# A change to a kernel

A Trainium2 kernel in raw Bass. Each change is traced through the code before it is run; then its result is given, and at the end why.

## The inputs

From the reference program:

~~~python
kernel_name = 'mk_gnn_ffn_d2_gnn_r8_33c9d3'
~~~

The reference program's inputs, by name, type and shape:

~~~text
x: float32 [6250, 256]
src: int32 [106250]
dst: int32 [106250]
L0_gnn_W1: float32 [256, 256]
L0_gnn_b1: float32 [256]
L0_gnn_W2: float32 [256, 256]
L0_gnn_b2: float32 [256]
L0_gnn_prelu_a: float32 []
L0_ffn_W_ih: float32 [1024, 256]
L0_ffn_W_hh: float32 [1024, 256]
L0_ffn_b_ih: float32 [1024]
L0_ffn_b_hh: float32 [1024]
L0_ffn_W_lin: float32 [2, 256]
L0_ffn_b_lin: float32 [2]
L0_ffn_fw_att: float32 [1, 256]
L0_ffn_bw_att: float32 [1, 256]
L1_gnn_W: float32 [8, 256, 32]
L1_gnn_a: float32 [8, 64]
L1_ffn_router_w1: float32 [256, 128]
L1_ffn_router_b1: float32 [128]
L1_ffn_router_w2: float32 [128, 6]
L1_ffn_router_b2: float32 [6]
L1_ffn_expert_w1: float32 [6, 256, 256]
L1_ffn_expert_b1: float32 [6, 256]
L1_ffn_expert_w2: float32 [6, 256, 256]
L1_ffn_expert_b2: float32 [6, 256]
L1_ffn_expert_w3: float32 [6, 256, 256]
L1_ffn_expert_b3: float32 [6, 256]
~~~

## The kernel

This version passes the check below. Parts that the changes do not touch are left out, as marked.

~~~python
from contextlib import ExitStack
import concourse.bass as bass
from concourse import mybir
F32 = mybir.dt.float32
I32 = mybir.dt.int32
ALU = mybir.AluOpType
ACT = mybir.ActivationFunctionType
AX = mybir.AxisListType
P = 128
N = 6250
D = 256
NB = 49
NP_ = NB * P
BG = 7
# ... lines 15 to 17 left out
TIT = 16
JT = 8
NIT = 52
# ... lines 21 to 24 left out
C = 125
L = 50
BIG = 1.0e30
SETTLED = 4.0e-6
NEXP = 6
HC = BC // 2
T2 = 256
RW = D + 2
# ... lines 33 to 38 stand in the diff
class Mem:
    semaphores = []
    def __init__(self, nc, ctx):
        self.nc, self.ctx = nc, ctx
    def sb(self, name, shape, dt=F32):
# ... lines 44 to 46 left out
    def sem(self, name):
        Mem.semaphores.append(self.nc.alloc_semaphore(name=name))
        return Mem.semaphores[-1]
# ... lines 50 to 55 left out
def stage_constants(nc, cst, io):
    with ExitStack() as ctx:
# ... lines 58 to 62 left out
        own_i, own_p = m.sb("c_own_i", [P, 1], I32), cst["own_p"]
# ... lines 64 to 72 left out
        def _(sp):
            sp.dma_start(dst_i[:], io["dstT"]).then_inc(loaded, 16)
            for name, view in cst["loads"]:
                sp.dma_start(cst[name][:], view).then_inc(loaded, 16)
            sp.wait_ge(loaded, 16 * (1 + len(cst["loads"])))
# ... lines 78 to 90 left out
        def _(dve):
# ... lines 92 to 95 left out
            dve.wait_ge(loaded, 16 * (1 + len(cst["loads"])))
            dve.tensor_copy(cst["first"][:, 0, :], dst_i[0:1, :]).then_inc(v, 1)
            dve.tensor_copy(cst["first"][:, 1, 0:NJ], dst_i[0:1, :].rearrange("p (g k) -> p g k", k=JT)[:, :, 0:1]
# ... lines 99 to 104 left out
            dve.tensor_tensor(cst["rel"][:, 1, 0:NT].rearrange("p (g k) -> p g k", k=JT),
                              dst_f[:].rearrange("p (g k) -> p g k", k=JT),
                              ps[:, 2, 0:NJ].unsqueeze(2).to_broadcast([P, NJ, JT]), ALU.subtract).then_inc(v, 1)
            dve.tensor_tensor(span[:, 0:NJ - 1], heads[:, 1:NJ], heads[:, 0:NJ - 1], ALU.subtract).then_inc(v, 1)
            dve.tensor_scalar(span[:, NJ - 1:NJ], heads[:, NJ - 1:NJ], -1.0, float(NP_ - 1), ALU.mult, ALU.add
# ... lines 110 to 113 left out
            dve.tensor_scalar(cst["wide"][:, 0:1], span[:, NJ:NJ + 1], float(P), None, ALU.is_ge).then_inc(v, 1)
            dve.tensor_scalar(cst["wide"][:, 1:2], span[:, NJ:NJ + 1], float(P), None, ALU.is_lt).then_inc(v, 1)
            dve.tensor_scalar(is_wide[:, 0:1], span[:, NJ:NJ + 1], float(P), None, ALU.is_ge).then_inc(v, 1)
            dve.tensor_scalar(is_wide[:, 1:2], span[:, NJ:NJ + 1], float(P), None, ALU.is_lt).then_inc(v, 1)
            dve.tensor_scalar(fixed[:], cst["iota"][0:1, 0:NJ], float(NB), float(P), ALU.min, ALU.mult).then_inc(v, 1)
            dve.tensor_copy(own_p[:], own_i[:]).then_inc(v, 1)
            dve.tensor_scalar(cst["by_tile"][:], cst["iota"][0:1, 0:REG // T2], float(T2), None, ALU.mult
# ... lines 121 to 129 left out
            dve.tensor_scalar(cst["sel"][:, 1:NJ], apart[:, 1:NJ], own_p[:, 0:1], None, ALU.is_equal).then_inc(v, 1)
# ... lines 131 to 144 left out
def stage_row_pass(nc, cst, name, kind, table, to, degrees=None, w=None, bias=None, own=None, acc=None):
    G4 = 8
    RT = 2 * TIT
    RG = RT // JT
# ... lines 149 to 151 left out
    turns = kind != "edge"
    firsts_of = {"edge": 0, "mid": 2, "last": 2}[kind]
    with ExitStack() as ctx:
# ... lines 155 to 165 left out
        if kind == "mid":
# ... lines 167 to 172 left out
        if kind == "last":
            at_node = [m.sb(f"{name}_at_node{b}", [P, 2, D]) for b in range(2)]
            row = [m.sb(f"{name}_row{b}", [P, D]) for b in range(2)]
# ... lines 176 to 186 left out
        issue = m.sem(f"{name}_issue")
# ... lines 188 to 191 left out
        per_store = 32 if degrees is not None and kind == "edge" else 16
        NV = {"edge": 2, "mid": 4, "last": 10}[kind]
        def windows(eng_type, at, n):
            return nc.values_load_multi_w_load_instructions(cst["window"][0:1, bass.ds(at, n)], engines=[eng_type],
                                                            min_val=0, max_val=NP_)[1]
        @block.sync
        def _(sp):
            sp.sem_inc(stored, 2 * per_store)
            if kind == "last":
                first = windows(mybir.EngineType.SP, 0, 2)
                for b in range(2):
                    for c in range(2):
                        sp.dma_start(at_node[b][:, c, :], own[c][bass.ds(first[b], P), :]).then_inc(node_in[b], 16)
            def round_of(i, last):
                first = windows(mybir.EngineType.SP, RG * i, RG if last else RG + firsts_of)
                for u in range(RG):
                    g, b = RG * i + u, u % 2
                    if kind == "edge":
                        sp.wait_ge(scaled, g + 3)
                    if kind == "mid":
                        sp.wait_ge(made_out, g + 3)
                    if kind == "last":
# ... lines 214 to 216 left out
                    sp.dma_start(to[bass.ds(first[u], P), :], frm[:]).then_inc(stored, 16)
                    if per_store == 32:
                        sp.dma_start(degrees[bass.ds(first[u], P), :], raw[b][:, D:D + 1]).then_inc(stored, 16)
# ... lines 220 to 228 left out
        def _(pool):
            for t in range(NT):
                if t % G4 == 0:
                    pool.wait_ge(summed, t + G4)
                    pool.sem_inc(issue, 1)
# ... lines 234 to 237 left out
        def _(act):
# ... lines 239 to 241 left out
            if kind == "mid":
                act.dma_start(by_block[:], degrees[0:NP_, :].rearrange("(b p) o -> b (p o)", p=P)).then_inc(deg_in, 16)
# ... lines 244 to 247 left out
            with act.Fori(0, ROUNDS) as i:
                if kind == "last":
                    first = windows(mybir.EngineType.Activation, RG * i, RG)
                for u in range(RG):
# ... lines 252 to 256 left out
                    act.sem_inc(issue, 1)
# ... lines 258 to 261 left out
                    if turns:
# ... lines 263 to 267 left out
                        act.sem_inc(issue, 1)
                        put = turned_x[b][:] if kind == "mid" else acc[:, 0:2, bass.ds(first[u], P)]
                        act.activation(put, psT[b][:, 0:D].rearrange("p (k n) -> p k n", k=2), ACT.Copy
                                       ).then_inc(turned_out, 1)
                    if kind == "mid":
                        act.wait_ge(made, g + 3)
                        act.wait_ge(stored, 16 * g + 16)
                        act.sem_inc(issue, 1)
# ... lines 276 to 279 left out
        def _(dve):
            dve.sem_inc(scaled, 2)
            def count_starts():
# ... lines 283 to 285 left out
                dve.tensor_scalar(none[:], deg[:], 0.0, float(EP), ALU.is_equal, ALU.mult).then_inc(deg_v, 1)
# ... lines 287 to 299 left out
                def link(ins):
                    at[0] += 1
                    ins.then_inc(v, 1)
                    dve.wait_ge(v, NV * g + at[0])
# ... lines 304 to 347 left out
            def one_group(g, u):
# ... lines 349 to 351 left out
                dve.tensor_copy(sel[:, u % OG, 0:1], cst["sel"][:, bass.ds(g, 1)]).then_inc(onehot_ready, 1)
# ... lines 353 to 371 left out
            def tiles_alone():
                if kind == "mid":
                    count_starts()
                dve.memset(acc[:], 0.0).then_inc(alone_added, 4)
                with dve.Fori(0, NT // 4) as i:
                    first = nc.values_load_multi_w_load_instructions(
# ... lines 378 to 389 left out
                with dve.Fori(0, NJ // 4) as i:
                    first = windows(mybir.EngineType.DVE, 4 * i, 4)
                    for u in range(4):
                        g = 4 * i + u
                        dve.wait_ge(raw_ready, g + 3)
                        dve.tensor_copy(window[u % 2][:], acc[:, :, bass.ds(first[u], P)]).then_inc(copied, 1)
# ... lines 396 to 483 left out
def stage_over_sums(nc, cst, io, acc):
    with ExitStack() as ctx:
# ... lines 486 to 507 left out
        def _(dve):
            dve.tensor_scalar(acc[:, 2, :], acc[:, 2, :], 1e-16, None, ALU.add).then_inc(v, 1)
            dve.wait_ge(v, 1)
            dve.reciprocal(acc[:, 2, :], acc[:, 2, :]).then_inc(v, 1)
# ... lines 512 to 522 left out
def stage_nodes(nc, cst, name, make, steps, loads=(), norm=True, keep=None, keep_row=False, hT=None, proj=None,
                outs=(), rows_too=None):
    turns = proj is not None
    with ExitStack() as ctx:
        m = Mem(nc, ctx)
        bufs = [[m.sb(f"{name}_in{i}{u}", [P, BG, D]) for i in range(len(loads))] for u in range(2)]
        pre = [m.sb(f"{name}_pre{u}", [P, BG, D]) for u in range(2)]
        row = [m.sb(f"{name}_row{u}", [P, BG, D]) for u in range(2)] if norm else pre
        tmp = m.sb(f"{name}_tmp", [P, BG, D])
# ... lines 532 to 539 left out
        psH = None
        if hT is not None:
            hfix = [m.sb(f"{name}_hfix{u}", [P, 2, BC]) for u in range(2)]
            psH = m.ps(f"{name}_psH", [P, 4, 512])
# ... lines 544 to 553 left out
        no = len(outs)
# ... lines 555 to 561 left out
        def _(sp):
# ... lines 563 to 566 left out
            def body(g, u, n):
                store_keep(g, u, n)
                if proj is not None:
                    sp.wait_ge(prod_out, BG * g + BG + 1)
                    for dram, a, b in outs:
                        sp.dma_start(batch(dram, g), y[u][:, :, a:b]).then_inc(stored[u], 16)
            def store_keep(g, u, n):
                if keep is not None:
                    sp.wait_ge(v, V0 + nv * g + (nv if keep_row else steps))
                    sp.dma_start(batch(keep, g), (row if keep_row else pre)[u][:]).then_inc(kept[u], 16)
                if rows_too is not None:
                    sp.wait_ge(v, V0 + nv * g + nv)
                    sp.dma_start(batch(rows_too, g), row[u][:]).then_inc(rows_kept[u], 16)
# ... lines 580 to 589 left out
        def _(pool):
            def body(g, u, n):
                pool.wait_ge(v, nv * g + nv)
                pool.sem_inc(loading, 1)
                for i, src in enumerate(loads):
                    pool.dma_start(bufs[u][i][:], batch(src, g)).then_inc(loaded[u], 16)
# ... lines 596 to 598 left out
        def _(dve):
            dve.sem_inc(v, V0)
            def body(g, u, n):
                at = [0]
                def link(ins):
                    at[0] += 1
                    ins.then_inc(v, 1)
                    dve.wait_ge(v, V0 + nv * g + at[0])
                if loads:
                    dve.wait_ge(loaded[u], 16 * len(loads) * n + 16 * len(loads))
# ... lines 609 to 634 left out
        def _(act):
            act.sem_inc(turn_out, 1)
            act.sem_inc(prod_out, 1)
            def fix(g, u):
                act.wait_ge(hturned, g + 1)
                act.activation(hfix[u][:], hT[:, 0:2, bass.ds(g * BC, BC)], ACT.Copy).then_inc(hfixed, 1)
# ... lines 641 to 701 left out
def stage_load(nc, name, pairs):
    with ExitStack() as ctx:
# ... lines 704 to 706 left out
        def _(sp):
            for to, view in pairs:
                sp.dma_start(to if isinstance(to, bass.AP) else to[:], view).then_inc(done, 16)
# ... lines 710 to 742 left out
def stage_sweeps(nc, cst, mem, name, sweeps, skip=0, unless=None, blanks=None):
# ... lines 744 to 746 left out
    with ExitStack() as ctx:
# ... lines 748 to 765 left out
        if blanks is not None:
            blank, everywhere = blanks
            written = m.sem(f"{name}_written")
            @block.sync
            def _(sp):
                for n in range(everywhere.shape[0]):
                    sp.dma_start(everywhere[n], blank[:]).then_inc(written, 16)
# ... lines 773 to 780 left out
        def _(pe):
            def from_inputs(step, u):
                for half in range(2):
                    for q, gate in enumerate(GATES):
                        col = gate * D + half * P
                        for kk in range(2):
                            pe.matmul(ps[u][half][:, q * C:(q + 1) * C], wih[:, kk, col:col + P],
                                      xs[:, kk, bass.ds(step, 1), :].rearrange("p a c -> p (a c)"),
                                      start=(q == 0 and kk == 0), stop=False, skip_group_check=True)
            def program():
                with pe.Fori(0, sweeps) as w:
                    with pe.Fori(0, LS // 2) as r:
# ... lines 793 to 811 left out
        def _(act):
            def program():
                with act.Fori(0, sweeps) as w:
                    with act.Fori(0, LS // 2) as r:
                        for u in range(2):
                            s = w * LS + 2 * r + u
                            for k in range(2):
                                act.wait_ge(gates[k], s + 1)
                                for q in (0, 1, 3, 2):
                                    to = qc[:, k, 0:C] if q == 3 else gs[:, k, q * C:(q + 1) * C]
                                    act.activation(to, ps[u][k][:, q * C:(q + 1) * C],
# ... lines 823 to 829 left out
        def _(pool):
            def program():
# ... lines 832 to 834 left out
                with pool.Fori(0, sweeps) as w:
                    with pool.Fori(0, LS) as s:
                        for k in range(2):
                            pool.wait_ge(h_ready[k], w * (LS + 1) + s + 2)
                            pool.tensor_copy(hs[:, k, bass.ds(s + skip, 1), :].rearrange("p a c -> p (a c)"), h[:, k, :]
# ... lines 840 to 842 left out
        def _(dve):
            def program():
                with dve.Fori(0, sweeps) as w:
# ... lines 846 to 850 left out
                    with dve.Fori(0, LS // 2) as r:
# ... lines 852 to 884 left out
def stage_gated_sums(nc, cst, io, hist):
    TC = 500
    NC_ = 13
    with ExitStack() as ctx:
# ... lines 889 to 892 left out
        w, inc = m.sb("gw", [P, 2, NP_]), m.sb("inc", [P, 2, NP_])
# ... lines 894 to 902 left out
        def _(sp):
            for to, frm in ((wl, io["W_lin"]), (bl, io["b_lin"].to_broadcast([P, 2])), (fw, io["fw"]), (bw, io["bw"])):
                sp.dma_start(to[:], frm).then_inc(w_in, 16)
# ... lines 906 to 917 left out
        def _(dve):
# ... lines 919 to 925 left out
            for i, (a, b) in enumerate(cols):
# ... lines 927 to 933 left out
                dve.tensor_tensor(w[:, :, a:b], hist[:, :, a:b], gate[:, 0:n].unsqueeze(1).to_broadcast([P, 2, n]),
                                  ALU.mult).then_inc(v, 1)
                dve.wait_ge(v, 5 * i + 3)
                for k in range(2):
                    first = 0.0 if i == 0 else inc[:, k, a - 1:a]
                    dve.tensor_tensor_scan(inc[:, k, a:b], one[:, 0:n], w[:, k, a:b], first, ALU.mult, ALU.add
# ... lines 940 to 942 left out
            def link(ins):
                at[0] += 1
                ins.then_inc(v, 1)
                dve.wait_ge(v, at[0])
# ... lines 947 to 956 left out
def stage_blank(nc, cst, blank, hist):
    with ExitStack() as ctx:
        done = Mem(nc, ctx).sem("bl_done")
        block = ctx.enter_context(nc.Block())
        @block.vector
        def _(dve):
            dve.memset(hist[:, :, N:NP_], 0.0).then_inc(done, 1)
            dve.memset(blank[:], 0.0).then_inc(done, 1)
            dve.wait_ge(done, 2)
            for r in range(blank.shape[1]):
                dve.tensor_scalar(blank[:, r, D + 1:D + 2], cst["own_p"][:], float(NP_ + (r % 2) * P), None, ALU.add
                                  ).then_inc(done, 1)
            dve.wait_ge(done, 2 + blank.shape[1])
def stage_head_scores(nc, cst, io, proj):
    with ExitStack() as ctx:
        m = Mem(nc, ctx)
        wt, at = m.sb("hs_wt", [D // H8, H8, D]), m.sb("hs_at", [D // H8, 2, H8])
        ps = m.ps("hs_ps", [P, 2, 2 * H8])
# ... lines 975 to 996 left out
def stage_own_scores(nc, cst, io, s_seg, lines):
    R = 4
    with ExitStack() as ctx:
# ... lines 1000 to 1004 left out
        cut = [m.sb(f"ow_cut{c}", [P, CE]) for c in range(2)]
# ... lines 1006 to 1008 left out
        run, carry, init = m.sb("ow_run", [1, P]), m.sb("ow_carry", [1, P]), m.sb("ow_init", [P, 1])
# ... lines 1010 to 1014 left out
        issue, loaded, scattered = m.sem("ow_issue"), m.sem("ow_loaded"), m.sem("ow_scattered")
# ... lines 1016 to 1018 left out
        def _(sp):
# ... lines 1020 to 1027 left out
            with sp.Fori(0, NIT // R - 1) as r:
                for u in range(R):
                    sp.wait_ge(turned, R * r + u + R + 1)
                    sp.dma_start(ga[u][:], runs[bass.ds(R * r + R + u, 1)].rearrange("a p j h -> (a p) j h")
                                 ).then_inc(own_in[u], 16)
            sp.wait_ge(node_in, 16 * TIT)
            to = lines[:, 0:3 * P].rearrange("(j i h) (c e) -> j c h i e", i=NIT, h=H8, c=3)
# ... lines 1035 to 1038 left out
            for c, (frm, step) in enumerate(((top, DONE), (cut[0], CUTS), (cut[1], CUTS))):
                sp.wait_ge(v, step)
                for j in range(TIT):
                    sp.dma_start(to[j, c], frm[j * H8:(j + 1) * H8, :].rearrange("h (i e) -> h i e", e=P)
# ... lines 1043 to 1045 left out
        def _(pool):
            pool.wait_ge(loaded, 16)
            for b in range(NB):
                pool.indirect_dma_start(cst["runs"], bass.IndirectOffsetOnAxis(cst["start"][:, b:b + 1], 0),
# ... lines 1050 to 1052 left out
        def _(pe):
            pe.sem_inc(turned, R)
            with pe.Fori(0, NIT // R) as r:
# ... lines 1056 to 1066 left out
        def _(act):
            act.sem_inc(copied, R)
            with act.Fori(0, NIT // R) as r:
                for u in range(R):
                    act.wait_ge(turned, R * r + u + R + 1)
                    act.sem_inc(issue, 1)
                    act.activation(own[:, bass.ds((R * r + u) * P, P)], ps[u][:], ACT.Copy).then_inc(copied, 1)
# ... lines 1074 to 1076 left out
            def link(ins):
                at[0] += 1
                ins.then_inc(v, 1)
                dve.wait_ge(v, at[0])
# ... lines 1081 to 1108 left out
def stage_attention(nc, cst, io, table, lines, acc):
# ... lines 1110 to 1112 left out
    with ExitStack() as ctx:
        m = Mem(nc, ctx)
        rows = m.sb("at_rows", [P, RB * TIT, W])
        ids = [m.sb(f"at_ids{i}", [P, TIT], I32) for i in range(2)]
# ... lines 1117 to 1119 left out
        line, run = m.sb("at_line", [1, 2, P]), m.sb("at_run", [1, P])
# ... lines 1121 to 1143 left out
        summed, added = m.sem("at_summed"), m.sem("at_added")
        forth_done = m.sem("at_forth_done")
        faded = m.sem("at_faded")
        issue = m.sem("at_issue")
# ... lines 1148 to 1175 left out
        def _(pool):
            with pool.Fori(0, NIT // RB) as r:
                for u in range(RB):
                    pool.wait_ge(ids_in[u % 2], 32 * r + 16 * (u // 2) + 16)
                    for t in range(TIT):
                        if t % G4 == 0:
                            pool.wait_ge(summed, AHEAD * r + TIT * u + t + G4)
                            pool.sem_inc(issue, 1)
# ... lines 1184 to 1187 left out
        def _(act):
            def prepare(n, u, step):
                if step == 5:
                    act.wait_ge(rows_in[u], 4 * TIT * (n - u) + 16 * TIT)
                    act.wait_ge(pe_turned, TURNS * n + 1)
                    act.sem_inc(issue, 1)
# ... lines 1194 to 1209 left out
            def group(n, u, left):
                act.wait_ge(ex_ready, n + 2)
                for t in range(TIT):
                    if t % G4 == 0:
                        act.wait_ge(summed, TIT * n + t + AHEAD - G4)
                        act.sem_inc(issue, 1)
# ... lines 1216 to 1224 left out
        def _(dve):
            dve.memset(acc[:], 0.0).then_inc(added, 2)
# ... lines 1227 to 1231 left out
            def prepare(n, b, step):
                at = [{7: 0, 9: ENDS[0], 11: CARRIES[0], 13: ENDS[1], 15: CARRIES[1]}.get(step, 0)]
                def mark(ins):
                    at[0] += 1
                    ins.then_inc(v, 1)
                def link(ins):
                    mark(ins)
                    dve.wait_ge(v, NV * n + at[0] + 2)
# ... lines 1240 to 1287 left out
            def program(joint):
# ... lines 1289 to 1303 left out
                def group(n, u, left):
                    for t in range(TIT):
# ... lines 1306 to 1310 left out
                        if t % (4 * joint) == 0:
                            _, first = nc.values_load_multi_w_load_instructions(
# ... lines 1313 to 1317 left out
                        if t == joint - 1:
                            dve.wait_ge(ex_ready, n + 2)
                            dve.wait_ge(added, (TIT // joint) * n + 2)
                            a = acc[:, :, bass.ds(first[0], 1)]
                            dve.tensor_tensor(a, a, factor[:, u, :].unsqueeze(2), ALU.mult).then_inc(faded, 1)
                        if t % joint == joint - 1:
                            g = t // joint
                            dve.wait_ge(summed, TIT * n + t + AHEAD + 1)
                            dve.wait_ge(added, (TIT // joint) * n + g + 2)
                            dve.wait_ge(faded, n + 1)
                            a = acc[:, :, bass.ds(first[g % 4], P)]
                            dve.tensor_tensor(a, a, part[g % 2][:, :, 0:P], ALU.add).then_inc(added, 1)
# ... lines 1330 to 1332 left out
        def _(pe):
# ... lines 1334 to 1357 left out
            def program(joint):
# ... lines 1359 to 1362 left out
                def group(n, u, left):
                    for t in range(TIT):
# ... lines 1365 to 1372 left out
                        if t % joint == 0:
                            pe.wait_ge(added, (TIT // joint) * n + g + 1)
# ... lines 1375 to 1387 left out
def stage_route(nc, cst, io, f_d, xs_d, plan, weights):
    with ExitStack() as ctx:
        m = Mem(nc, ctx)
        f = [[m.sb(f"ro_f{u}{k}", [P, BG, RW]) for k in range(2)] for u in range(2)]
        rw1, rb1, rw2, rb2 = m.sb("rw1", [P, 2, P]), m.sb("rb1", [P, 1]), m.sb("rw2", [P, NEXP]), m.sb("rb2", [1, NEXP])
        fT, rh = m.sb("ro_fT", [P, 2, BC]), m.sb("ro_rh", [P, BC])
        lg, pr, oh1, oh2, key, both, place = (m.sb(f"ro_{n}", [P, BG, NEXP])
                                              for n in ("lg", "pr", "oh1", "oh2", "key", "both", "place"))
        s = [m.sb(f"ro_s{i}", [P, BG, 1]) for i in range(8)]
        base, taken = m.sb("ro_base", [P, NEXP]), m.sb("ro_taken", [P, BG + 1, NEXP])
        token = m.sb("ro_token", [P, BG])
        pos_f = m.sb("ro_pos_f", [P, BG, 2])
        pos = [m.sb(f"ro_pos{u}", [P, BG, 2], I32) for u in range(2)]
        more, nt, upto = m.sb("ro_more", [1, NEXP, REG // T2]), m.sb("ro_nt", [1, NEXP]), m.sb("ro_upto", [1, NEXP])
        past, past_nt = m.sb("ro_past", [1, STEPS + 2, NEXP]), m.sb("ro_past_nt", [1, STEPS + 2, NEXP])
        expert, tile, row = (m.sb(f"ro_{n}", [1, STEPS + 2]) for n in ("expert", "tile", "row"))
        psT = [m.ps(f"ro_psT{i}", [P, 512]) for i in range(2)]
        psh = [m.ps(f"ro_psh{i}", [P, 512]) for i in range(2)]
        psl, psc = m.ps("ro_psl", [P, 512]), m.ps("ro_psc", [P, 2, BG * NEXP])
# ... lines 1407 to 1417 left out
        def _(sp):
            for to, frm in ((rw1, rows2(io["rw1"])), (rb1, io["rb1"]), (rw2, io["rw2"]), (rb2, io["rb2"])):
                sp.dma_start(to[:], frm).then_inc(w_in, 16)
            for g in range(NG):
                if g >= 2:
                    sp.wait_ge(scattered[g % 2], 32 * BG * (g // 2))
                for k in range(2):
                    sp.dma_start(f[g % 2][k][:, :, 0:D], blocks_of(f_d)[g]).then_inc(f_in[g % 2], 16)
                if g == 1:
                    for to, frm in weights:
                        sp.dma_start(to, frm).then_inc(experts_in, 16)
# ... lines 1429 to 1432 left out
        def _(pool):
            for g in range(NG):
                pool.wait_ge(placed, g + 1)
                for b in range(BG):
                    for k in range(2):
                        pool.indirect_dma_start(xs_d, bass.IndirectOffsetOnAxis(pos[g % 2][:, b, k:k + 1], 0),
# ... lines 1439 to 1462 left out
        def _(pe):
            pe.wait_ge(w_in, 64)
            for g in range(NG):
# ... lines 1466 to 1486 left out
                for b in range(BG):
                    pe.matmul(psl[:, b * NEXP:(b + 1) * NEXP], rh[:, b * P:(b + 1) * P], rw2[:], start=True, stop=False)
                    ins = pe.matmul(psl[:, b * NEXP:(b + 1) * NEXP], cst["ones"][0:1, :], rb2[:], start=False, stop=True)
# ... lines 1490 to 1497 left out
        def _(dve):
            dve.tensor_scalar(base[:], cst["iota"][:, 0:NEXP], float(REG), None, ALU.mult).then_inc(v, 1)
            iota = cst["iota"][:, 0:NEXP].unsqueeze(1).to_broadcast([P, BG, NEXP])
            def wide(t):
                return t[:].to_broadcast([P, BG, NEXP])
            for g in range(NG):
                u = g % 2
                at = [0]
                def mark(ins):
                    at[0] += 1
                    ins.then_inc(v, 1)
                def link(ins):
                    mark(ins)
                    dve.wait_ge(v, NV * g + at[0] + 1)
                def pick(first, val, oh):
# ... lines 1513 to 1515 left out
                    link(dve.tensor_reduce(first[:], key[:], AX.X, ALU.min))
                    link(dve.tensor_tensor(oh[:], iota, wide(first), ALU.is_equal))
                dve.wait_ge(lgs, g + 1)
                link(dve.tensor_copy(lg[:], psl[:, 0:BG * NEXP].rearrange("p (b e) -> p b e", b=BG)))
# ... lines 1520 to 1530 left out
                mark(dve.tensor_scalar(token[:], cst["iota"][:, g * BG:(g + 1) * BG], float(P), cst["own_p"][:, 0:1],
# ... lines 1532 to 1536 left out
                mark(dve.tensor_copy(taken[:, 0, :], base[:] if g == 0 else taken[:, BG, :]))
                assert at[0] == PICKED, at[0]
                dve.wait_ge(expd, 2 * g + 2)
                link(dve.tensor_scalar(s[0][:], s[5][:], 1.0, None, ALU.add))
                link(dve.reciprocal(s[0][:], s[0][:]))
# ... lines 1542 to 1549 stand in the diff
                    link(dve.tensor_tensor(taken[:, b + 1, :], taken[:, b, :], total[:, b, :], ALU.add))
                link(dve.tensor_tensor(place[:], taken[:, 0:BG, :], psc[:, 0, :].rearrange("p (b e) -> p b e", b=BG),
                                       ALU.add))
                for k, oh in enumerate((oh1, oh2)):
                    link(dve.tensor_tensor(key[:], oh[:], place[:], ALU.mult))
# ... lines 1555 to 1557 left out
                mark(dve.tensor_copy(s[7][:], s[0][:]))
# ... lines 1559 to 1563 left out
            def step(ins):
                at[0] += 1
                ins.then_inc(planned, 1)
                dve.wait_ge(planned, at[0])
            S2 = STEPS + 2
            step(dve.tensor_tensor(upto[:], taken[0:1, BG, :], base[0:1, :], ALU.subtract))
            step(dve.tensor_tensor(more[:], upto[:].unsqueeze(2).to_broadcast([1, NEXP, REG // T2]),
                                   cst["by_tile"][0:1, 0:REG // T2].unsqueeze(1).to_broadcast([1, NEXP, REG // T2]),
                                   ALU.is_gt))
            step(dve.tensor_reduce(nt[:].unsqueeze(2), more[:], AX.X, ALU.add))
            step(dve.tensor_tensor_scan(upto[:], cst["ones"][0:1, 0:NEXP], nt[:], 0.0, ALU.mult, ALU.add))
            steps = cst["iota"][0:1, 0:S2]
            step(dve.tensor_tensor(past[:], steps.unsqueeze(2).to_broadcast([1, S2, NEXP]),
                                   upto[:].unsqueeze(1).to_broadcast([1, S2, NEXP]), ALU.is_ge))
            step(dve.tensor_reduce(expert[:].unsqueeze(2), past[:], AX.X, ALU.add))
            step(dve.tensor_tensor(past_nt[:], past[:], nt[:].unsqueeze(1).to_broadcast([1, S2, NEXP]), ALU.mult))
            step(dve.tensor_reduce(tile[:].unsqueeze(2), past_nt[:], AX.X, ALU.add))
            step(dve.tensor_tensor(tile[:], steps, tile[:], ALU.subtract))
            step(dve.tensor_scalar(row[:], expert[:], float(REG), None, ALU.mult))
            step(dve.scalar_tensor_tensor(out=row[:], in0=tile[:], scalar=float(T2), in1=row[:], op0=ALU.mult,
                                          op1=ALU.add))
            step(dve.tensor_scalar(row[:], row[:], float(NEXP * REG), None, ALU.min))
            step(dve.tensor_scalar(expert[:], expert[:], float(NEXP - 1), None, ALU.min))
            step(dve.tensor_copy(plan["row"][:], row[:]))
            step(dve.tensor_copy(plan["expert"][:], expert[:]))
def stage_experts(nc, cst, xs_d, plan, allw, out):
    with ExitStack() as ctx:
        m = Mem(nc, ctx)
        cur = [m.sb(f"ex_w{u}", [P, WT]) for u in range(2)]
        x = [m.sb(f"ex_x{u}", [P, 2, RW]) for u in range(2)]
        xT, h1, h2, y = ([m.sb(f"ex_{n}{u}", [P, 2, T2]) for u in range(2)] for n in ("xT", "h1_", "h2_", "y"))
        ids = [m.sb(f"ex_ids{u}", [P, 2], I32) for u in range(2)]
        psT = [m.ps(f"ex_psT{u}", [P, 2, T2]) for u in range(2)]
        ps1 = [m.ps(f"ex_ps1{u}", [P, 2, T2]) for u in range(2)]
        ps2 = [m.ps(f"ex_ps2{u}", [P, 2, T2]) for u in range(2)]
        psy = [m.ps(f"ex_psy{u}", [P, 2, D]) for u in range(2)]
        x_in = [m.sem(f"ex_x_in{u}") for u in range(2)]
        turned, xT_ready = m.sem("ex_turned"), m.sem("ex_xT_ready")
# ... lines 1602 to 1608 stand in the diff
                                                            min_val=0, max_val=top)[1]
        @block.sync
        def _(sp):
            def load(first, u):
                sp.dma_start(x[u][:], xs_d[bass.ds(first, T2), :].rearrange("(c p) w -> p c w", p=P)
                             ).then_inc(x_in[u], 16)
            first = load_plan("row", mybir.EngineType.SP, 0, 2, NEXP * REG)
            for u in range(2):
                load(first[u], u)
            with sp.Fori(0, STEPS // 2) as i:
                first = load_plan("row", mybir.EngineType.SP, 2 * i + 2, 2, NEXP * REG)
                for u in range(2):
                    sp.wait_ge(y_ready, 2 * i + u + 3)
                    sp.sem_inc(issue, 1)
                    sp.wait_ge(turned, 2 * i + u + 1)
                    sp.sem_inc(issue, 1)
# ... lines 1625 to 1646 stand in the diff
            act.sem_inc(h1_ready, 4)
            act.sem_inc(h2_ready, 4)
            def take(s, u):
                act.wait_ge(turned, s + 1)
                act.wait_ge(l1, s + 1)
                act.sem_inc(issue, 1)
                act.activation(xT[u][:], psT[u][:], ACT.Copy).then_inc(xT_ready, 1)
            def bend(s, u, ps, to, made, ready, used, col):
                act.wait_ge(used, s + 1)
                act.wait_ge(made, s + 3)
                act.sem_inc(issue, 1)
                for half in range(2):
                    act.activation(to[u][:, half, :], ps[u][:, half, :], ACT.Relu,
# ... lines 1660 to 1662 left out
            with act.Fori(0, STEPS // 2) as i:
# ... lines 1664 to 1669 left out
        def _(dve):
            dve.sem_inc(y_ready, 2)
            dve.sem_inc(w3_ready, 1)
            def copy12(s, u, e):
                dve.wait_ge(l2, s + 1)
                dve.wait_ge(h2_ready, 2 * s + 2)
                dve.tensor_copy(cur[u][:, 0:W3], allw[:, bass.ds(e, 1), 0:W3].rearrange("p a w -> p (a w)")
                                ).then_inc(w12_ready, 1)
            def copy3(s, u, e):
                dve.wait_ge(l3, s + 1)
                dve.wait_ge(y_ready, s + 1)
                dve.tensor_copy(cur[u][:, W3:WT], allw[:, bass.ds(e, 1), W3:WT].rearrange("p a w -> p (a w)")
                                ).then_inc(w3_ready, 1)
            e = load_plan("expert", mybir.EngineType.DVE, 0, 2, NEXP - 1)
# ... lines 1684 to 1686 left out
            def pair(i):
                e = load_plan("expert", mybir.EngineType.DVE, 2 * i + 1, 3, NEXP - 1)
                for u in range(2):
                    s = 2 * i + u
                    copy3(s + 1, 1 - u, e[u])
# ... lines 1692 to 1698 stand in the diff
                    dve.tensor_tensor(y[u][:], psy[u][:], cur[u][:, B3:B3 + D].unsqueeze(1).to_broadcast([P, 2, D]),
                                      ALU.add).then_inc(biased, 1)
                    dve.wait_ge(biased, s + 1)
                    dve.wait_ge(ids_ready, s + 1)
                    for c in range(2):
                        ins = dve.tensor_scalar(y[u][:, c, :], y[u][:, c, :], x[u][:, c, D:D + 1], None, ALU.mult)
                    ins.then_inc(y_ready, 1)
            pair(0)
            with dve.Fori(1, STEPS // 2) as i:
                pair(i)
        @block.tensor
        def _(pe):
# ... lines 1711 to 1734 left out
            with pe.Fori(0, STEPS // 2) as i:
                for u in range(2):
# ... lines 1737 to 1742 left out
                    pe.wait_ge(y_ready, s + 1)
# ... lines 1744 to 1748 left out
def build(nc, io, out):
    def dram(name, shape, dt=F32):
        return nc.dram_tensor(name, shape, dt, kind="Internal").ap()
    Mem.semaphores = []
    with ExitStack() as ctx:
        m = Mem(nc, ctx)
        cst = {
            "ident": m.sb("ident", [P, P]), "before": m.sb("before", [P, P]), "iota": m.sb("iota", [P, P]), "ones": m.sb("ones", [P, P]),
            "rel": m.sb("rel", [P, 2, NT + 2]), "first": m.sb("first", [1, 2, NT], I32),
            "wide": m.sb("wide", [1, 2], I32),
            "sel": m.sb("sel", [P, NJ]), "window": m.sb("window", [1, NJ], I32), "ids": m.sb("ids", [P, NT], I32),
            "own_p": m.sb("own_p", [P, 1]), "by_tile": m.sb("by_tile", [1, REG // T2]),
            "slope": m.sb("slope", [P, 1]), "start": m.sb("run_start", [P, NB], I32), "runs": dram("runs", (EP, H8)),
        }
        cst["loads"] = [("slope", io["prelu_a"].to_broadcast([P, 1])), ("ids", io["srcT"])]
# ... lines 1764 to 1769 stand in the diff
            acc = Mem(nc, lctx).sb("acc", [P, 3, NP_ + P])
            hist = acc[:, 0:2, 0:NP_]
            with ExitStack() as gctx:
                gm = Mem(nc, gctx)
                w1, w2 = gm.sb("w1", [P, 2, D]), gm.sb("w2", [P, 2, D])
                b1, b2 = gm.sb("b1", [P, D]), gm.sb("b2", [P, D])
                stage_load(nc, "gw", [(w1, rows2(io["W1T"])), (w2, rows2(io["W2T"])),
                                      (b1, io["b1"].to_broadcast([P, D])), (b2, io["b2"].to_broadcast([P, D])),
                                      (xn_d[NP_:NP_ + P, :], io["x"][NP_:NP_ + P, :])])
                stage_nodes(nc, cst, "n1", make_plain, 1, loads=[io["x"][0:NP_, :]], keep=xn_d[0:NP_, :], keep_row=True,
                            proj=w1, outs=[(tables[0][0:NP_, :], 0, D)])
                stage_row_pass(nc, cst, "s1", "edge", tables[0], tables[1], degrees=deg_d, acc=acc)
                stage_row_pass(nc, cst, "s2", "mid", tables[1], tables[0], degrees=deg_d, w=w2, bias=b1, acc=acc)
                renew_semaphores(nc)
                stage_row_pass(nc, cst, "s3", "edge", tables[0], tables[1], acc=acc)
                stage_row_pass(nc, cst, "s4", "last", tables[1], x1_d, bias=b2, own=[io["x"], xn_d], acc=acc)
            renew_semaphores(nc)
            with ExitStack() as sctx:
# ... lines 1788 to 1794 left out
                blank = sm.sb("blank", [P, 8, RW])
                stage_blank(nc, cst, blank, hist)
                stage_sweeps(nc, cst, mem, "sg", 1, skip=SKIP)
                stage_sweeps(nc, cst, mem, "sw", 1,
                             blanks=(blank, xs_d.rearrange("(n r p) c -> n p r c", r=8, p=P)))
# ... lines 1800 to 1802 left out
            with ExitStack() as actx:
# ... lines 1804 to 1806 left out
                h_t, s_seg = dram("h_t", (NP_, D + H8)), dram("s_seg", (NP_, H8))
                def make_x2(dve, link, g, bufs, pre, tmp, psH):
                    link(dve.tensor_tensor(pre[:], turned_back(psH), bufs[0][:], ALU.add))
                stage_nodes(nc, cst, "n4", make_x2, 1, loads=[x1_d[0:NP_, :]], keep=x2_d, hT=hist, proj=proj,
                            outs=[(h_t, 0, D + H8), (s_seg, D + H8, D + 2 * H8)])
        with ExitStack() as ectx:
            em = Mem(nc, ectx)
            lines = dram("score_lines", (NT * H8, 3 * P + 2))
            stage_own_scores(nc, cst, io, s_seg, lines)
# ... lines 1816 to 1822 stand in the diff
            plan = {n: em.sb(f"plan_{n}", [1, STEPS + 2], I32) for n in ("row", "expert")}
            weights = [(allw[:, e, at:at + 2 * D].rearrange("p (k n) -> p k n", k=2), io[n][:, e])
                       for e in range(NEXP) for n, at in (("ew1", W1), ("ew2", W2), ("ew3", W3))]
# ... lines 1826 to 1832 stand in the diff
    src = np.concatenate([a["src"], np.zeros(EP - E, np.int32)]).reshape(NT, P)
    dst = np.concatenate([a["dst"], np.full(EP - E, NP_ - 1, np.int32)]).reshape(NT, P)
    tiles = lambda t: np.ascontiguousarray(t.reshape(NIT, TIT, P).transpose(0, 2, 1))
    row = lambda v: np.ascontiguousarray(v.reshape(1, -1))
    gate_cols = lambda v: np.ascontiguousarray(v.reshape(4, 2, P)[list(GATES)].transpose(2, 1, 0).reshape(P, 8))
# ... lines 1838 to 1842 left out
    halves = lambda w: np.ascontiguousarray(w.reshape(NEXP, 2, P, D).transpose(2, 0, 1, 3))
    cols2 = lambda b: np.ascontiguousarray(b.reshape(NEXP, 2, P).transpose(2, 0, 1))
    return {
        "x": np.concatenate([a["x"], np.zeros((NP_ + P - N, D), np.float32)]),
# ... lines 1847 to 1853 left out
        "b_lin": row(a["L0_ffn_b_lin"]), "fw": half_cols(a["L0_ffn_fw_att"]), "bw": half_cols(a["L0_ffn_bw_att"]),
# ... lines 1855 to 1860 left out
        "rb1": a["L1_ffn_router_b1"].reshape(P, 1), "rw2": a["L1_ffn_router_w2"], "rb2": row(a["L1_ffn_router_b2"]),
# ... lines 1862 to 1864 left out
        "b1": row(a["L0_gnn_b1"]), "b2": row(a["L0_gnn_b2"]),
    }
def kernel(**inputs):
    import numpy as np
    import concourse.bacc as bacc
    from concourse.bass_utils import run_bass_kernel_spmd
    nc = bacc.Bacc("TRN2", target_bir_lowering=False, num_devices=1)
# ... lines 1872 to 1878 stand in the diff
~~~

## The check

Each version is built for the chip and then run in the instruction-level simulator with its race detector on. The run must end, and the outputs must be finite and agree with the reference within bounds. A version can fail by a data race, a semaphore race, a deadlock, NaN or inf, wrong values, a read of memory that it has not written, or a refusal by the build. The simulator fills memory that was never written with NaN and refuses most reads of bytes that still belong to an earlier tile.

## Change 1, to the kernel above

~~~diff
--- before.py
+++ after.py
@@ -33,6 +33,7 @@
 REG = 6400
 STEPS = 54
 XR = NEXP * REG + 512
+YR = NP_ + T2
 W1, W2, W3 = 0, 2 * D, 4 * D + 4
 B1, B2, B3 = 4 * D, 4 * D + 2, 6 * D + 4
 WT = B3 + D
@@ -1542,8 +1543,8 @@
                 dve.wait_ge(f_in[g % 2], 32 * (g // 2) + 32)
                 mark(dve.tensor_copy(f[u][0][:, :, D:D + 1], s[0][:]))
                 mark(dve.tensor_tensor(f[u][1][:, :, D:D + 1], s[5][:], s[0][:], ALU.mult))
-                for k in range(2):
-                    mark(dve.tensor_copy(f[u][k][:, :, D + 1:D + 2], token[:].unsqueeze(2)))
+                mark(dve.tensor_copy(f[u][0][:, :, D + 1:D + 2], token[:].unsqueeze(2)))
+                mark(dve.tensor_scalar(f[u][1][:, :, D + 1:D + 2], token[:].unsqueeze(2), float(YR), None, ALU.add))
                 dve.wait_ge(ranked, g + 1)
                 total = psc[:, 1, :].rearrange("p (b e) -> p b e", b=BG)
                 for b in range(BG):
@@ -1602,7 +1603,7 @@
         w12_ready, w3_ready = m.sem("ex_w12_ready"), m.sem("ex_w3_ready")
         l1, h1_ready, l2, h2_ready, l3 = (m.sem(f"ex_{n}") for n in ("l1", "h1_ready", "l2", "h2_ready", "l3"))
         ids_ready, biased, y_ready = m.sem("ex_ids_ready"), m.sem("ex_biased"), m.sem("ex_y_ready")
-        added, issue = m.sem("ex_added"), m.sem("ex_issue")
+        issue, put = m.sem("ex_issue"), [m.sem(f"ex_put{u}") for u in range(2)]
         block = ctx.enter_context(nc.Block())
         def load_plan(name, eng_type, at, n, top):
             return nc.values_load_multi_w_load_instructions(plan[name][0:1, bass.ds(at, n)], engines=[eng_type],
@@ -1625,22 +1626,17 @@
                     load(first[u], u)
             for u in range(2):
                 sp.wait_ge(x_in[u], 16 * (STEPS // 2 + 1))
-            sp.wait_ge(added, 32 * STEPS)
+            for u in range(2):
+                sp.wait_ge(put[u], 16 * STEPS)
         @block.gpsimd
         def _(pool):
-            def add(s, u):
-                pool.wait_ge(y_ready, s + 3)
-                if not (isinstance(s, int) and s == 0):
-                    pool.wait_ge(added, 32 * s)
-                pool.sem_inc(issue, 1)
-                for c in range(2):
-                    pool.indirect_dma_start(out, bass.IndirectOffsetOnAxis(ids[u][:, c:c + 1], 0), y[u][:, c, :],
-                                            None, compute_op=ALU.add).then_inc(added, 16)
-            for u in range(2):
-                add(u, u)
-            with pool.Fori(1, STEPS // 2) as i:
+            with pool.Fori(0, STEPS // 2) as i:
                 for u in range(2):
-                    add(2 * i + u, u)
+                    pool.wait_ge(y_ready, 2 * i + u + 3)
+                    pool.sem_inc(issue, 1)
+                    for c in range(2):
+                        pool.indirect_dma_start(out, bass.IndirectOffsetOnAxis(ids[u][:, c:c + 1], 0), y[u][:, c, :],
+                                                None).then_inc(put[u], 16)
         @block.scalar
         def _(act):
             act.sem_inc(xT_ready, 2)
@@ -1692,7 +1688,7 @@
                     copy12(s + 2, u, e[u + 1])
                     dve.wait_ge(x_in[u], 16 * i + 16)
                     if not (isinstance(i, int) and i == 0):
-                        dve.wait_ge(added, 32 * s - 32)
+                        dve.wait_ge(put[u], 32 * i)
                     dve.tensor_copy(ids[u][:], x[u][:, :, D + 1:D + 2].rearrange("p c w -> p (c w)")
                                     ).then_inc(ids_ready, 1)
                     dve.wait_ge(l3, s + 3)
@@ -1764,6 +1760,7 @@
         stage_constants(nc, cst, io)
         tables = [dram(f"table{i}", (NP_ + P, D)) for i in range(2)]
         xn_d, x1_d = (dram(n, (NP_ + P, D)) for n in ("xn_d", "x1_d"))
+        x3_d, y_d = dram("x3_d", (NP_, D)), dram("y_d", (2 * YR, D))
         x2_d, f_d, xs_d = dram("x2_d", (NP_, D)), dram("f_d", (NP_, D)), dram("xs_d", (XR, RW))
         deg_d = dram("deg_d", (NP_ + P, 1))
         with ExitStack() as lctx:
@@ -1816,7 +1813,7 @@
             acc = em.sb("acc_att", [P, 3, NP_ + P])
             stage_attention(nc, cst, io, h_t, lines, acc)
             stage_over_sums(nc, cst, io, acc)
-            stage_nodes(nc, cst, "n5", make_x2, 1, loads=[x2_d], keep=out[0:NP_, :], hT=acc, rows_too=f_d)
+            stage_nodes(nc, cst, "n5", make_x2, 1, loads=[x2_d], keep=x3_d, hT=acc, rows_too=f_d)
         with ExitStack() as ectx:
             em = Mem(nc, ectx)
             allw = em.sb("allw", [P, NEXP, WT])
@@ -1826,7 +1823,11 @@
             weights += [(allw[:, :, at:at + 2], io[n]) for n, at in (("eb1", B1), ("eb2", B2))]
             weights += [(allw[:, e, B3:B3 + D], io["eb3"][:, e, :].to_broadcast([P, D])) for e in range(NEXP)]
             stage_route(nc, cst, io, f_d, xs_d, plan, weights)
-            stage_experts(nc, cst, xs_d, plan, allw, out)
+            stage_experts(nc, cst, xs_d, plan, allw, y_d)
+        def make_total(dve, link, g, bufs, pre, tmp, psH):
+            link(dve.tensor_tensor(tmp[:], bufs[0][:], bufs[1][:], ALU.add))
+            link(dve.tensor_tensor(pre[:], tmp[:], bufs[2][:], ALU.add))
+        stage_nodes(nc, cst, "to", make_total, 2, loads=[x3_d, y_d[0:NP_, :], y_d[YR:YR + NP_, :]], norm=False, keep=out)
 def layout(z):
     import numpy as np
     a = {k: np.asarray(v) for k, v in z.items()}
@@ -1872,7 +1873,7 @@
     arrays = layout(inputs)
     io = {k: nc.dram_tensor(f"in_{k}", a.shape, mybir.dt.from_np(a.dtype), kind="ExternalInput").ap()
           for k, a in arrays.items()}
-    out = nc.dram_tensor("out", (NP_ + T2, D), F32, kind="ExternalOutput").ap()
+    out = nc.dram_tensor("out", (NP_, D), F32, kind="ExternalOutput").ap()
     build(nc, io, out)
     r = run_bass_kernel_spmd(nc, [{f"in_{k}": a for k, a in arrays.items()}], core_ids=[0])
     return r.results[0]["out"][0:N]
~~~

### Trace

1. The diff, hunk by hunk.
 - `YR = NP_ + T2` = 6272 + 256 = 6528.
 - Route: column D+1 of `f[u][1]` becomes `token + YR`; that of `f[u][0]` stays `token`.
 - Experts: `added` goes and `put[0..1]` comes.
 - SP tail: waits on `put[u]` at `16 * STEPS`.
 - Pool: one `Fori(0, STEPS // 2)`, plain scatter without `compute_op`, no wait on earlier scatters.
 - DVE: `put[u] >= 32 * i` before `ids[u]` is rewritten.
 - Build: new DRAM `x3_d`, `y_d` (13056 rows); n5 keeps to `x3_d`; experts write `y_d`; a new stage "to" sums three loads into `out`.
 - `out` becomes (NP_, D).

2. Route marks. Two marks leave and two enter (`tensor_copy`, `tensor_scalar`), so the `v` count per group is unchanged. `token` is written by a mark before the PICKED point. The later `link(dve.tensor_scalar(s[0][:], s[5][:], ...` waits for a count that includes it, so the new read is ordered. The operands are SBUF fp32 with an immediate, which is legal on VectorE. Largest id: 6271 + 6528 = 12799 < 13056, exact in fp32 and in bounds.

3. Does the write to `f[u][1]` meet an older scatter? SP waits `scattered[g % 2]` at `32 * BG * (g // 2)` before loading, and DVE waits `f_in[g % 2]` before writing the columns. That wait stands above the changed lines, so the buffer is free.

4. `put` counts. Each step issues two scatters at 16, so 32 per step, and each u runs 27 steps. Final value 32 * 27 = 864, and `16 * STEPS` = 16 * 54 = 864. The tail wait is reachable and exact.

5. DVE reuse. Step s = 2i + u.
 - i = 0: nothing has used `ids[u]`; the wait is skipped.
 - i = 1: needs `put[u]` >= 32, both scatters of step u.
 - i = 13: 416 = 13 steps of that u.
 - i = 26: 832 = 26 steps.
 The wait precedes the `ids[u]` copy and both writes of `y[u]` on the same engine, so both scatter sources are protected. Can a later scatter's early increments fill the count? The scatter of iteration i needs `y_ready` from DVE after this wait, so none can be in flight.

6. Pool waits. `dve.sem_inc(y_ready, 2)` and one increment per step give s + 3 after step s. Pool waits `2 * i + u + 3`: 3 for step 0, 29 for s = 26, 56 for s = 53. DVE reaches 56 after its last step. Step s needs the put of s - 2 only, so there is no cycle: less is waited for than before.

7. Removed: `pool.wait_ge(added, 32 * s)`, which ordered every scatter after all earlier ones. What did it guard? Formerly a token's two rows accumulated into one `out` row, a read-modify-write. Now choice 0 goes to `token` and choice 1 to `token + YR`, and each appears once, so real rows are disjoint.

8. Blank rows. `stage_blank` puts `NP_ + (r % 2) * P + own_p` in column D+1. A 256-row tile has c = 0 on rows 6272..6399 and c = 1 on 6400..6527, disjoint within a step. Between steps they coincide. 12544 routed rows make 49 full tiles of work, and six partial tails usually raise this to about 52. Later steps have `row` capped at `NEXP * REG`, where every row is blank. With 52 used, steps 52 and 53 both write all of rows 6272..6527.

9. Are 52 and 53 ordered? Step 53's DVE work waits `put[1]` for step 51, and Pool waits only `y_ready`. No semaphore waits for step 52's scatter. The Trainium skill's DMA page says that being on one queue does not order two DMAs' completions, so on the chip either write may land last. Steps s and s + 2 are ordered through `put[u]`; only neighbours are open.

10. Can that overlap alter a result? The blanks' column D is 0.0, so `y` is multiplied by zero: both write zeros. The "to" stage reads `y_d[0:NP_]` and `y_d[YR:YR + NP_]`, that is 0..6271 and 6528..12799. The shared rows are never read. The remaining question is whether the detector reports two plain writes from one queue.

11. Printed evidence for that. In `stage_row_pass` "mid", `stored` starts at 32, and `act.wait_ge(stored, 16 * g + 16)` ensures only that stores through g - 2 have ended. SP then stores `to[bass.ds(first[u], P), :]`. Where every span is below P, windows begin less than 128 rows apart, so stores g - 1 and g overlap from one queue. Unless the lines left out add a wait, that passing code holds the same shape of overlap. This is evidence about the checker and not about the hardware. The route's many scatters into `xs_d` on the Pool queue are unwaited among themselves within a group, though to distinct rows. The point stays partly open.

12. Are all read rows of `y_d` written? Route covers all 49 blocks of 128, padding included, with both k, so every token below 6272 has one row in each half. 54 steps bound the work: six tails add at most five tiles to 49. SP's final `put` wait holds the block until the data has landed.

13. Stage "to". `make_total` has two linked operations and `steps` is 2. `tmp` is written, waited for, then read. `x3_d` is filled by n5, which also still writes `f_d` through `rows_too`. `batch` receives (NP_, D) views in all four cases, and `keep=out` matches the new shape. Nine tiles of 7 * 256 * 4 = 7168 bytes make 64512 bytes per partition after `ectx` has closed. The lines where `norm=False` sets `nv`, and where `kept` guards `pre`, are left out. The parameter existed before the change, and n4 already stores `pre` through `keep`.

14. Weighing. Values, counts, bounds and reuse close. The riskiest new access is the pair of blank-row scatters of adjacent steps on rows 6272..6527, ordered by no semaphore; it would be a data race if reported. It is harmless to the values, and the overlapping SP stores suggest that the checker accepts one queue's order. A pass is forecast by a modest margin, with a data race as the alternative.

Verdict before the run: it passes the check (chance of passing: 58 in 100).

### Result

The version failed with a data race.

~~~text
RaceCondition: Single-core race (core 0)
WRITE(y_d) without proper synchronization with prior op WRITE(y_d) that updates ex_put1 to 832, but this WRITE only waited on ex_put1 >= 800. Both are SDMA packets (numbered per (queue, engine) ring, over the whole run, in the order their producers registered them): prior is packet #4431 on SWDGE queue 0 (qPoolDynamic) engine 0; current is packet #4433 on SWDGE queue 0 (qPoolDynamic) engine 0: same ring (engine 0), but no packet from #4431 up to (not including) #4433 carries DMB or WB, and a bit on the later packet itself orders nothing before it. Remedy: DMB or WB on the earlier packet (or on [cut]
Prior Instruction I-29911 :  PL DMACopy out=[dt.float32@y_d_set:[[256, 13056], [1, 256]]] in=[dt.float32@ex_y1_set+256:[[512, 128], [1, 256]], dt.int32@ex_ids1_set+1:[[2, 128], [1, 1]], R[Pool_last_index_29909]] queue=qPoolDynamic mode=Copy oob_is_err=True cce_op=AluOpType.bypass single_packet=False ant_dge_precooked=False  update:S[ex_put1]+=16
Current Instruction I-29901 :  PL DMACopy out=[dt.float32@y_d_set:[[256, 13056], [1, 256]]] in=[dt.float32@ex_y0_set+256:[[512, 128], [1, 256]], dt.int32@ex_ids0_set+1:[[2, 128], [1, 1]], R[Pool_last_index_29899]] queue=qPoolDynamic mode=Copy oob_is_err=True cce_op=AluOpType.bypass single_packet=False ant_dge_precooked=False  update:S[ex_put0]+=16
~~~

## Trying a fix

Step 9 found it: no semaphore orders neighbouring blank-row scatters. The prior write lifts `ex_put1` to 832 (step 51); the current one, from `ex_y0`, inherits only 800, so it is step 52. Each `u` needs its own spare rows; a Pool wait would restore serialization. The remedy is cut.

~~~diff
--- before.py
+++ after.py
@@ -966,5 +966,5 @@
             dve.wait_ge(done, 2)
             for r in range(blank.shape[1]):
-                dve.tensor_scalar(blank[:, r, D + 1:D + 2], cst["own_p"][:], float(NP_ + (r % 2) * P), None, ALU.add
+                dve.tensor_scalar(blank[:, r, D + 1:D + 2], cst["own_p"][:], float(2 * YR + T2), None, ALU.add
                                   ).then_inc(done, 1)
             dve.wait_ge(done, 2 + blank.shape[1])
@@ -1595,4 +1595,5 @@
         xT, h1, h2, y = ([m.sb(f"ex_{n}{u}", [P, 2, T2]) for u in range(2)] for n in ("xT", "h1_", "h2_", "y"))
         ids = [m.sb(f"ex_ids{u}", [P, 2], I32) for u in range(2)]
+        spare, spared = m.sb("ex_spare", [P, 4]), m.sem("ex_spared")
         psT = [m.ps(f"ex_psT{u}", [P, 2, T2]) for u in range(2)]
         ps1 = [m.ps(f"ex_ps1{u}", [P, 2, T2]) for u in range(2)]
@@ -1667,4 +1668,8 @@
             dve.sem_inc(y_ready, 2)
             dve.sem_inc(w3_ready, 1)
+            for k in range(4):
+                dve.tensor_scalar(spare[:, k:k + 1], cst["own_p"][:], float(YR + NP_ + k * P), None, ALU.add
+                                  ).then_inc(spared, 1)
+            dve.wait_ge(spared, 4)
             def copy12(s, u, e):
                 dve.wait_ge(l2, s + 1)
@@ -1690,6 +1695,8 @@
                     if not (isinstance(i, int) and i == 0):
                         dve.wait_ge(put[u], 32 * i)
-                    dve.tensor_copy(ids[u][:], x[u][:, :, D + 1:D + 2].rearrange("p c w -> p (c w)")
-                                    ).then_inc(ids_ready, 1)
+                    for c in range(2):
+                        ins = dve.tensor_scalar(ids[u][:, c:c + 1], x[u][:, c, D + 1:D + 2],
+                                                spare[:, 2 * u + c:2 * u + c + 1], None, ALU.min)
+                    ins.then_inc(ids_ready, 1)
                     dve.wait_ge(l3, s + 3)
                     dve.tensor_tensor(y[u][:], psy[u][:], cur[u][:, B3:B3 + D].unsqueeze(1).to_broadcast([P, 2, D]),
@@ -1761,5 +1768,5 @@
         tables = [dram(f"table{i}", (NP_ + P, D)) for i in range(2)]
         xn_d, x1_d = (dram(n, (NP_ + P, D)) for n in ("xn_d", "x1_d"))
-        x3_d, y_d = dram("x3_d", (NP_, D)), dram("y_d", (2 * YR, D))
+        x3_d, y_d = dram("x3_d", (NP_, D)), dram("y_d", (2 * YR + T2, D))
         x2_d, f_d, xs_d = dram("x2_d", (NP_, D)), dram("f_d", (NP_, D)), dram("xs_d", (XR, RW))
         deg_d = dram("deg_d", (NP_ + P, 1))
~~~

Blank ids start at 13312 and the minimum brings them to 12800..13055 for `u` = 0 and 13056..13311 for `u` = 1. Routed ids end at 12799 and stay as they are. Neighbouring steps are then disjoint, and steps s and s + 2 are ordered through `put[u]`. New risks are the minimum with an int32 output, a slightly larger SBUF total, and a fault in the stage "to" that the race hid. Chance of passing: 83 in 100.

The patched version passed the check.

The run confirms that the race is gone with separate spare rows for each `u`, and that the minimum may write int32 ids. It does not test the hunks one by one, and the patched version was not run on a chip. The patch cures the fault for the check without a wait between neighbouring scatters, so the change keeps its overlap. It gives up 256 more rows of `y_d` and the single id copy per step.

## Why change 1 failed

The rule that decides the case stands in the message and in the Trainium skill's DMA page: one ring does not by itself order two writes. Before the change, `pool.wait_ge(added, 32 * s)` protected the same shared blank ids. The result does not depend on the order: both writes are zeros, and rows 6272..6527 are never read.

On a chip. Only the checker objects to this; by the code and the pages no harm to the result on a chip follows (not run).

The trace in hindsight. Steps 7 to 9 reached the removed wait, the shared ids and the missing order. Steps 11 and 14 then went wrong: "the overlapping SP stores suggest that the checker accepts one queue's order". That carried an inference about SP stores, which step 11 itself made conditional on unprinted lines, over to Pool scatters. Step 9 had already stated the opposite rule from the DMA page, and the check fails any data race whatever the values. The printed `2 * i + u + 3` wait and `put[u]` wait were, with the shared ids of step 8, enough to forecast the data race.

Steps 8 and 9 also took only steps 52 and 53 as their example. With step 8's own count of 52 used steps, step 51 is the last tail. Blank rows in its second block share 6400..6527 with step 52, one pair earlier and the pair reported. Step 8's "disjoint within a step" holds, but the tails deserved the same test against the following step. The patched version separates the ids by `u`, so it covers a tail and a wholly blank tile alike.

Step 7's "ordered every scatter after all earlier ones" says too much. The old wait stood before the loop over `c`, so it ordered a step after earlier steps but not the two scatters of one step with each other. Those two name disjoint rows.

To carry over. When a wait that ordered DMA writes is removed, list the rows that any two writes left unordered may share, padding rows and those of the last partial tile included. Equal values and one queue do not excuse unordered writes to the same rows in this check.
